# A change to a kernel

A Trainium2 kernel in raw Bass. Each change is traced through the code before it is run; then its result is given, and at the end why.

## The inputs

The reference program's inputs, by name, type and shape:

~~~text
x: float32 [4, 256, 256]
ctx_512: float32 [4, 256, 64]
L0_attn_Wq: float32 [256, 256]
L0_attn_Wk: float32 [256, 64]
L0_attn_Wv: float32 [256, 64]
L0_attn_Wo: float32 [256, 256]
L0_xattn_Wq: float32 [256, 256]
L0_xattn_Wkv_expand: float32 [512, 64]
L0_xattn_Wout: float32 [256, 256]
L0_ffn_gate_w: float32 [8, 256]
L0_ffn_w_gate: float32 [8, 256, 176]
L0_ffn_w_up: float32 [8, 256, 176]
L0_ffn_w_down: float32 [8, 176, 256]
L0_ffn_sw_gate: float32 [256, 176]
L0_ffn_sw_up: float32 [256, 176]
L0_ffn_sw_down: float32 [176, 256]
~~~

## The kernel

This version passes the check below. Parts that the changes do not touch are left out, as marked.

~~~python
from contextlib import ExitStack
import concourse.bass as bass
from concourse import mybir
ALU = mybir.AluOpType
ACT = mybir.ActivationFunctionType
F32 = mybir.dt.float32
BF16 = mybir.dt.bfloat16
I32 = mybir.dt.int32
U32 = mybir.dt.uint32
AX = mybir.AxisListType
P = 128
B, S, E = 4, 256, 256
T = B * S
NT = T // P
KC = E // P
H1, G1, D1 = 32, 8, 8
H2, D2, LAT = 16, 16, 64
HG = 4
NX, F = 8, 176
FT = (NX + 1) * F
FC = (FT + P - 1) // P
FCR = NX * F // P
FL = FT - (FC - 1) * P
DOWN_CUT = FC // 2
PARTS = 3
Q_PART = (0, 1, 2, 0, 1, 0)
K_PART = (0, 0, 0, 1, 1, 2)
STACK = len(Q_PART)
ROWS = STACK * 16
EPS = 1e-5
RSQRT_GUESS = 0x5F3759DF
NEWTON = 3
NBANK = 8
NPLACE = 3
N_WEIGHTS = 6
MISC = NBANK - 1
VBANK = 6
GROUPS = [(0, b, g) for b in range(B) for g in range(G1)] + [(1, b, g) for b in range(B) for g in range(H2 // HG)]
PER = (G1, H2 // HG)
DH = (D1, D2)
NK = (G1, H2)
NH = (H1, H2)
class Timeline:
    def __init__(self):
        self.pass1, self.pass2 = {}, {}
        self.items = {}
        self.chain = {}
        for b in range(1, B):
            s = PER[0] * (b - 1)
            for i, kind in enumerate(("q1", "k1", "v1")):
                self.add(s + i, 1, (kind, b))
            self.slow_split(s + 1, "q1", b)
            self.hook(s + 2, "split", "k1", b)
            self.hook(s + 3, "stack_first", b)
        for b in range(B):
            s = (PER[0] * b + 5) if b < 2 else PER[0] * b + 3
            self.add(s, 1, ("k2", b))
            self.slow_split(s + 1, "k2", b)
            self.add(s + 1, 1, ("v2", b))
        for i in range(N_WEIGHTS):
            self.hook(PER[0] + 3 + 2 * i, "weights", i)
        ready = {(0, b): 0 for b in range(B)}
        p1 = p2 = -1
        n = 0
        while n < len(GROUPS):
            a, b, _ = GROUPS[n]
            for i in range(PER[a]):
                p1 = max(p1 + 1, ready[a, b])
                self.pass1[p1] = n + i
            self.add(p1 + 1, 1, ("neg", a, b))
            self.hook(p1 + 1, "negmax", a, b)
            p2 = max(p2, p1 + 2)
            for i in range(PER[a]):
                p2 = p2 + 1
                self.pass2[p2] = n + i
                if i % HG == HG - 1:
                    self.hook(p2 + 1, "put", n + i - HG + 1)
            s = p2 + 1
            i = B * a + b + NPLACE
            if B <= i < 2 * B:
                self.hook(s, "stack_k2", i - B)
            self.hook(s, "fetch", a, b)
            self.hook(s + 3, "scale", a, b)
            self.add(s + 4, 0, ("out", a, b))
            self.hook(s + 4, "stats", a + 1, b)
            self.hook(s + 5, "norm", a + 1, b)
            self.add(s + 6, 1, ("turn", a + 1, b))
            if a == 0:
                self.add(s + 7, 1, ("q2", b))
                self.hook(s + 8, "split", "q2", b)
                ready[1, b] = s + 10
            else:
                self.add(s + 7, 1, ("router", b))
                self.hook(s + 8, "gates_a", b)
                self.hook(s + 9, "gates_b", b)
                self.add(s + 10, 1, ("gates", b))
            n += PER[a]
        self.attn_steps = p2 + 2
        self.moe0 = self.attn_steps
        self.steps = self.moe0 + 2 * FC + 1
    def slow_split(self, s, *piece):
        self.hook(s, "rest", *piece)
        self.hook(s, "middle", *piece)
        self.hook(s + 1, "split", *piece)
    def hook(self, s, *what):
        self.chain.setdefault(s, []).append(what)
    def add(self, s, slot, what):
        self.items.setdefault((s, slot), []).append(what)
def rsqrt_steps(eng, link, y, v, t, done=None):
    for k in range(NEWTON):
        link(eng.tensor_tensor(t, y, y, ALU.mult))
        link(eng.tensor_tensor(t, t, v, ALU.mult))
        link(eng.tensor_scalar(t, t, -0.5, 1.5, ALU.mult, ALU.add))
        last = eng.tensor_tensor(y, y, t, ALU.mult)
        if done is None or k < NEWTON - 1:
            link(last)
        else:
            last.then_inc(done, 1)
def decoder_kernel(nc, x, w_first, w_small, w_latent, w_up, w_down, w_down_last, out):
    line = Timeline()
    with ExitStack() as stack:
        def sb(name, shape, dt=F32):
            return stack.enter_context(nc.sbuf_tensor(name, shape, dt))
        def sem(name):
            return stack.enter_context(nc.semaphore(name))
        def sems(name, n):
            return [sem(f"{name}{i}") for i in range(n)]
        def scratch(name, shape, dt):
            return nc.dram_tensor(name, shape, dt, kind="Internal").ap()
        q_dram = [scratch(f"q_parts{a}", (PARTS, E, T), BF16) for a in range(2)]
        k_dram = [scratch(f"k_parts{a}", (STACK, NK[a] * DH[a], T), BF16) for a in range(2)]
        o_dram = [scratch(f"o_raw{a}", (DH[a] + 1, NH[a], T), F32) for a in range(2)]
        ps = stack.enter_context(nc.psum_tensor("ps", [P, NBANK, 512], F32))
        psb = ps[:, :, :].bitcast(BF16)
        res = sb("res", [P, NT, E])
        xnT = sb("xnT", [P, KC, T])
        stats = sb("stats", [P, 4, 2, 6])
        mean_var = sb("mean_var", [P, 4, 2, 2])
        var_eps = sb("var_eps", [P, 4, 2])
        rstd = sb("rstd", [P, 4, 2])
        newton = sb("newton", [P, 4, 2])
        w_small_s = sb("w_small_s", [P, KC, 3 * E + NX])
        wo_s = [w_small_s[:, :, 0:E], w_small_s[:, :, 2 * E:3 * E]]
        wq2 = w_small_s[:, :, E:2 * E]
        gate_T = w_small_s[:, :, 3 * E:3 * E + NX]
        up_s = sb("up_s", [P, 2, KC, FT])
        down = sb("down", [P, FC, E])
        NQKV = E + 2 * G1 * D1
        shared = sb("shared", [P, 5 * 512])
        wqkv = shared[:, 0:KC * NQKV].rearrange("p (c n) -> p c n", c=KC)
        latent = shared[0:LAT, KC * NQKV:KC * NQKV + T + 2 * E]
        wkv2 = latent[:, 0:2 * E]
        ctx_T = latent[:, 2 * E:2 * E + T]
        silu = shared[:, 0:2 * 512].rearrange("p (c n) -> p c n", c=2)
        hidden = shared[:, 2 * 512:4 * 512].rearrange("p (c n) -> p c n", c=2)
        mid = shared[:, 4 * 512:5 * 512]
        ident = sb("ident", [P, P])
        identb = sb("identb", [P, P], BF16)
        mask = sb("mask", [P, P], BF16)
        ones = sb("ones", [PARTS, S], BF16)
        select = sb("select", [PARTS * NX, NX * F], BF16)
        number = sb("number", [P, NX])
        q_stack = sb("q_stack", [ROWS + PARTS, H1, NPLACE, S], BF16)
        k_stack = sb("k_stack", [ROWS + PARTS, H2, NPLACE, S], BF16)
        NPB = 2
        exact = sb("exact", [P, NPB, KC, S])
        parts = sb("parts", [P, NPB, PARTS, KC, S], BF16)
        v_s = [sb("v0", [P, NT, G1 * (D1 + 1) + 32]), sb("v1", [P, NT, H2 * (D2 + 1) + 32])]
        v_head = [v_s[a][:, :, 0:(G1, H2)[a] * (DH[a] + 1)].rearrange("p t (h d) -> p t h d", d=DH[a] + 1)
                  for a in range(2)]
        rowmax = sb("rowmax", [P, 2, 2 * H1])
        neg_rest = sb("neg_rest", [P, 2, 2 * H1])
        neg_parts = sb("neg_parts", [P, 2, PARTS, 2 * H1], BF16)
        neg_T = sb("neg_T", [H1, 2, PARTS, S], BF16)
        probs = sb("probs", [P, 2, 3, 512])
        xn_first = probs[:, :, :, :].rearrange("p a b c -> p (a b c)")[:, 0:B * 2 * E]\
            .rearrange("p (b h e) -> p b h e", b=B, h=2)
        xn = sb("xn", [P, 2, E])
        NRAW = 2 * HG
        o_raw = sb("o_raw", [P, NRAW, S])
        o_T = sb("o_T", [P, KC, S])
        r_T = sb("r_T", [P, S])
        logits = sb("logits", [P, 2, NX])
        shifted = sb("shifted", [P, 2, NX])
        expd = sb("expd", [P, 2, NX])
        prob = sb("prob", [P, 2, NX])
        small = sb("small", [P, 4, 2])
        top = sb("top", [P, 2, 8])
        top_at = sb("top_at", [P, 2, 8], U32)
# ... lines 190 to 227 left out
        s_raw = sem("o_raw_copied")
        s_put = sems("o_raw_stored", len(GROUPS) // HG)
        s_vones = sem("v_ones_set")
        s_oT = sem("o_T_loaded")
# ... lines 232 to 246 left out
        def linker(eng, s):
            count = [0]
            def link(ins, n=1):
                count[0] += n
                ins.then_inc(s, n)
                eng.wait_ge(s, count[0])
                return ins
            return link
# ... lines 255 to 259 left out
        def by_pool(piece):
            return piece[0] == "k2" or (piece[0] == "q1" and piece[1] > 0)
# ... lines 262 to 264 left out
        split_no = [splitter[:i + 1].count(splitter[i]) for i in range(len(pieces))]
        n_stores = {"q1": KC, "q2": KC, "k1": PARTS, "k2": PARTS * KC}
        def stores_until(i):
            return sum(n_stores[pieces[k][0]] for k in range(i % NPB, i + 1, NPB))
        def chains(kind):
            found = [w[1:] for s in range(line.steps) for w in line.chain.get(s, []) if w[0] == kind]
            return {w: i for i, w in enumerate(found)}
        order = {k: chains(k) for k in ("negmax", "scale", "gates_a", "gates_b")}
        norm_of = {(0, b): b for b in range(B)} | {w: B + i for w, i in chains("norm").items()}
        NORM_ORDER = {k: ab for ab, k in norm_of.items()}
        last_group = {GROUPS[n][:2]: n for n in range(len(GROUPS))}
        def head_slots(n):
            a, _, g = GROUPS[n]
            return slice(g, H1, G1) if a == 0 else slice(HG * g, HG * g + HG)
        def place_of(a, b):
            return (B * a + b) % NPLACE
        block = stack.enter_context(nc.Block())
        @block.sync
        def _(sp):
            def load_x(b):
                sp.dma_start(res[:, 2 * b:2 * b + 2, :], x[b].rearrange("(h p) e -> p h e", p=P)).then_inc(s_x[b], 16)
# ... lines 286 to 292 left out
            for place in range(NPLACE):
                sp.dma_start(k_stack[ROWS:ROWS + PARTS, :, place, :],
                             ones[:, None, :].to_broadcast([PARTS, H2, S])).then_inc(s_ones, 16)
            def store_parts(piece):
                kind, b = piece
                i = piece_of[piece]
                a = 0 if kind in ("q1", "k1") else 1
                dram = (q_dram if kind[0] == "q" else k_dram)[a]
                rows = min(P, dram.shape[1])
                buf = i % NPB
                sp.wait_ge(s_split[splitter[i]], split_no[i])
                for c in range(dram.shape[1] // rows):
# ... lines 305 to 308 left out
                    for part in range(PARTS):
                        slots = [j for j in range(STACK) if K_PART[j] == part]
                        sp.dma_start(dst[:, slots[0]:slots[-1] + 1, :],
                                     parts[0:rows, buf, part, c, :][:, None, :].to_broadcast([rows, len(slots), S]))\
                          .then_inc(s_parts_out[buf], 16)
            def stored(piece):
                i = piece_of[piece]
                sp.wait_ge(s_parts_out[i % NPB], 16 * stores_until(i))
            def place_free(a, b):
                i = B * a + b - NPLACE
                if i >= 0:
                    sp.wait_ge(s_p2, 2 * last_group[i // B, i % B] + 2)
            def load_q(a, b):
                d = DH[a]
                tok = slice(b * S, b * S + S)
                r = 0
                for n in range(PARTS, 0, -1):
                    sp.dma_start(q_stack[r:r + n * d, 0:NH[a], place_of(a, b), :],
                                 q_dram[a][0:n, :, tok].rearrange("j (d h) t -> (j d) h t", d=d))\
                      .then_inc(s_qst[a][b], 16)
                    r += n * d
            def load_k(a, b):
                d = DH[a]
                sp.dma_start(k_stack[0:STACK * d, 0:NK[a], place_of(a, b), :],
                             k_dram[a][:, :, b * S:b * S + S].rearrange("j (d h) t -> (j d) h t", d=d))\
                  .then_inc(s_kst[a][b], 16)
            def stack_first(b):
                stored(("q1", b))
                place_free(0, b)
                sp.wait_ge(s_qzero, min(b + 1, NPLACE))
                load_q(0, b)
                stored(("k1", b))
                sp.wait_ge(s_kzero, 1)
                load_k(0, b)
# ... lines 343 to 345 left out
            for s in range(line.steps):
                for what, *arg in line.chain.get(s, []):
                    if what == "split":
                        store_parts(tuple(arg))
                        if arg[0] == "q2":
                            b = arg[1]
                            stored(("q2", b))
                            place_free(1, b)
                            load_q(1, b)
                    if what == "weights":
                        i, = arg
                        if i < 2 * KC:
                            w, c = divmod(i, KC)
                            sp.dma_start(up_s[:, w, c, :], w_up[:, w, c, :]).then_inc(s_moe, 16)
                        elif i < 2 * KC + 1:
                            sp.dma_start(down[:, 0:DOWN_CUT, :], w_down[:, 0:DOWN_CUT, :]).then_inc(s_moe, 16)
                            sp.wait_ge(s_const, 1)
                            for p in range(1, PARTS):
                                sp.dma_start(select[NX * p:NX * p + NX, :], select[0:NX, :]).then_inc(s_sel, 16)
                        else:
                            sp.dma_start(down[:, DOWN_CUT:FC - 1, :], w_down[:, DOWN_CUT:FC - 1, :])\
                              .then_inc(s_moe, 16)
                            sp.dma_start(down[0:FL, FC - 1, :], w_down_last).then_inc(s_moe, 16)
                    if what == "stack_first":
                        stack_first(*arg)
                    if what == "stack_k2":
                        b, = arg
                        stored(("k2", b))
                        place_free(1, b)
                        load_k(1, b)
                    if what == "put":
                        n0, = arg
                        a, b, g0 = GROUPS[n0]
                        d = DH[a]
                        tok = slice(b * S, b * S + S)
                        sp.wait_ge(s_raw, n0 + HG)
                        for j in range(HG):
                            hs = slice(G1 * j + g0, G1 * j + g0 + HG) if a == 0 else slice(j, H2, HG)
                            sp.dma_start(o_dram[a][:, hs, tok],
                                         o_raw[32 * j:32 * j + d + 1, n0 % NRAW:n0 % NRAW + HG, :])\
                              .then_inc(s_put[n0 // HG], 16)
                    if what == "negmax":
                        a, b = arg
                        i = order["negmax"][a, b]
                        sp.wait_ge(s_item, number_of["neg", a, b] + 1)
                        for p in range(PARTS):
                            sp.dma_start(q_stack[ROWS + p:ROWS + p + 1, 0:NH[a], place_of(a, b), :],
                                         neg_T[0:NH[a], i % 2, p, :]).then_inc(s_nst[a][b], 16)
                    if what == "fetch":
                        a, b = arg
                        i = order["scale"][a, b]
                        d = DH[a]
                        tok = slice(b * S, b * S + S)
                        for n0 in range(last_group[a, b] + 1 - PER[a], last_group[a, b], HG):
                            sp.wait_ge(s_put[n0 // HG], 16 * HG)
                        if i >= 1:
                            sp.wait_ge(s_scaled, i)
                            sp.wait_ge(s_mm, number_of["out", (i - 1) // B, (i - 1) % B] + 1)
                        sp.dma_start(r_T[:, :], o_dram[a][d:d + 1, :, tok].to_broadcast([d // KC, NH[a], S]))\
                          .then_inc(s_rT, 16)
                        sp.dma_start(o_T[:, :, :], o_dram[a][0:d, :, tok].rearrange("(c d) h t -> (d h) c t", c=KC))\
                          .then_inc(s_oT, 16)
                if s in (line.moe0 + FC, line.moe0 + 2 * FC):
                    hf = 0 if s == line.moe0 + FC else 1
                    for k in range(2):
                        sp.wait_ge(s_y, 2 * hf + k + 1)
                        sp.dma_start(out[2 * hf + k].rearrange("(h p) e -> p h e", p=P),
                                     res[:, 4 * hf + 2 * k:4 * hf + 2 * k + 2, :]).then_inc(s_out, 16)
            sp.wait_ge(s_out, 16 * B)
        def piece_views(piece):
            i = piece_of[piece]
            rows, chunks = (G1 * D1, 1) if piece[0] == "k1" else (P, KC)
            return exact[0:rows, i % NPB, 0:chunks, :], *(parts[0:rows, i % NPB, j, 0:chunks, :]
                                                          for j in range(PARTS))
        def split(eng, link, piece):
            r, hi, mid_, lo = piece_views(piece)
            eng.wait_ge(s_item, number_of[piece] + 1)
            link(eng.tensor_tensor(r, r, hi, ALU.subtract))
            link(eng.tensor_copy(mid_, r))
            eng.tensor_tensor(lo, r, mid_, ALU.subtract).then_inc(s_split[0], 1)
        @block.gpsimd
        def _(pool):
            link = linker(pool, seq_p)
            link(pool.memset(ident[:, :], 0.0))
            pool.affine_select(out=ident[:, :], in_=ident[:, :], compare_op=ALU.not_equal, fill=1.0, base=0,
                               pattern=[[-1, P]], channel_multiplier=1).then_inc(s_ident, 1)
            pool.memset(ones[:, :], 1.0).then_inc(s_onesrow, 1)
            pool.memset(v_s[0][:, :, :], 1.0).then_inc(s_vones, 1)
            pool.memset(k_stack[0:ROWS, 0:G1, :, :].bitcast(U32), 0).then_inc(s_kzero, 1)
            pool.memset(q_stack[0:ROWS, :, 0, :].bitcast(U32), 0).then_inc(s_qzero, 1)
            pool.wait_ge(s_ident, 1)
            pool.tensor_copy(identb[:, :], ident[:, :])
            link(pool.memset(mask[:, :], 0.0))
            pool.affine_select(out=mask[:, :], in_=mask[:, :], compare_op=ALU.is_ge, fill=-1e30, base=0,
# ... lines 440 to 450 left out
            for s in range(line.steps):
                if s in line.pass2:
                    n = line.pass2[s]
                    for u, count in ((0, 2 * n + 1), (2, 2 * n + 2)):
                        blk = probs[:, n % 2, u, :].rearrange("p (h q) -> p h q", h=HG)
                        pool.wait_ge(s_exp, count)
                        pool.affine_select(out=blk, in_=blk, compare_op=ALU.is_ge, fill=0.0, base=0,
                                           pattern=[[0, HG], [1, P]], channel_multiplier=-1).then_inc(s_keep, 1)
                for what, *arg in line.chain.get(s, []):
                    piece = tuple(arg)
                    if what == "rest":
                        r, hi, _, _ = piece_views(piece)
                        pool.wait_ge(s_item, number_of[piece] + 1)
                        pool.tensor_tensor(r, r, hi, ALU.subtract).then_inc(s_rest, 1)
                    if what == "split" and by_pool(piece):
                        r, _, mid_, lo = piece_views(piece)
                        pool.wait_ge(s_middle, split_no[piece_of[piece]])
                        pool.tensor_tensor(lo, r, mid_, ALU.subtract).then_inc(s_split[1], 1)
                    if what == "stats":
                        k = norm_of[piece]
                        pool.wait_ge(s_stats, k - B + 1)
# ... lines 472 to 474 left out
        def _(act):
            def copy(dst, src, scale=None):
                return act.activation(dst, src, ACT.Copy, scale=scale) if scale else act.copy(dst, src)
            def copy_item(it):
                if it[0] == "out":
                    return
                k = number_of[it]
                bank = k % NBANK if k < len(first) else MISC
                act.wait_ge(s_mm, k + 1)
                kind = it[0]
                if kind == "turn":
                    b = it[2]
                    last = copy(xnT[:, :, b * S:b * S + S], ps[:, bank, :].rearrange("p (c t) -> p c t", c=KC))
                elif kind in ("q1", "q2", "k1", "k2"):
                    i = piece_of[it]
                    buf = i % NPB
                    rows, chunks = (G1 * D1, 1) if kind == "k1" else (P, KC)
                    scale = {"q1": D1 ** -0.5, "q2": D2 ** -0.5}.get(kind)
                    if i >= NPB:
                        j = i - NPB
                        act.wait_ge(s_split[splitter[j]], split_no[j])
                        act.wait_ge(s_parts_out[buf], 16 * stores_until(j))
                    src = ps[0:rows, bank, 0:chunks * S].rearrange("p (c t) -> p c t", c=chunks)
                    copy(exact[0:rows, buf, 0:chunks, :], src, scale)
                    last = copy(parts[0:rows, buf, 0, 0:chunks, :], src, scale)
                elif kind == "v1":
                    b = it[1]
                    act.wait_ge(s_vones, 1)
                    last = copy(v_head[0][:, 2 * b:2 * b + 2, :, 0:D1],
                                ps[:, bank, 0:2 * G1 * D1].rearrange("p (t g d) -> p t g d", t=2, d=D1))
                elif kind == "v2":
                    b = it[1]
                    act.wait_ge(s_vones, 2)
                    last = copy(v_head[1][:, 2 * b:2 * b + 2, :, 0:D2],
                                ps[:, bank, :].rearrange("p (t h d) -> p t h d", t=2, d=D2))
                elif kind == "neg":
                    a, b = it[1:]
                    i = order["negmax"][a, b]
                    if i >= 2:
                        a0, b0 = (i - 2) // B, (i - 2) % B
                        act.wait_ge(s_nst[a0][b0], 16 * PARTS)
                    last = copy(neg_T[0:NH[a], i % 2, :, :],
                                psb[0:NH[a], bank, 0:PARTS * S].rearrange("p (j t) -> p j t", j=PARTS))
                elif kind == "router":
                    last = copy(logits[:, :, :], ps[:, bank, 0:2 * NX].rearrange("p (t e) -> p t e", t=2))
                else:
                    b = it[1]
                    last = copy(gates_T[:, b * S:b * S + S], psb[0:PARTS * NX, bank, 0:S])
                last.then_inc(s_item, 1)
            for it in first:
                copy_item(it)
            for s in range(line.steps):
                for it in line.items.get((s, 0), []):
                    copy_item(it)
                n = line.pass2.get(s)
                if n is not None:
                    act.wait_ge(s_p2, 2 * n + 1)
                    if n >= 2:
                        act.wait_ge(s_pv, n - 1)
                    act.activation(probs[:, n % 2, 0, :], ps[:, 3, :], ACT.Exp).then_inc(s_exp, 1)
                for it in line.items.get((s, 1), []):
                    copy_item(it)
                if n is not None:
                    act.wait_ge(s_p2, 2 * n + 2)
                    act.activation(probs[:, n % 2, 1:3, :], ps[:, 4:6, :], ACT.Exp).then_inc(s_exp, 1)
                before = line.pass2.get(s - 1)
                if before is not None:
                    act.wait_ge(s_pv, before + 1)
                    if before >= NRAW:
                        act.wait_ge(s_put[(before - NRAW) // HG], 16 * HG)
                    copy(o_raw[:, before % NRAW, :], ps[:, VBANK, 0:S]).then_inc(s_raw, 1)
                c = s - line.moe0
                if 0 <= c < 2 * FC:
                    rows = FL if c % FC == FC - 1 else P
                    act.wait_ge(s_g, c + 1)
                    if c >= 2:
                        act.wait_ge(s_h, c - 1)
                    act.activation(silu[0:rows, c % 2, :], ps[0:rows, c % 2, :], ACT.Silu).then_inc(s_silu, 1)
                for what, *arg in line.chain.get(s, []):
                    if what == "middle":
                        piece = tuple(arg)
                        r, _, mid_, _ = piece_views(piece)
                        act.wait_ge(s_rest, split_no[piece_of[piece]])
                        copy(mid_, r).then_inc(s_middle, 1)
                    if what == "gates_a":
                        act.wait_ge(s_ga, order["gates_a"][tuple(arg)] + 1)
                        act.activation(expd[:, :, :], shifted[:, :, :], ACT.Exp).then_inc(s_gexp, 1)
        @block.vector
        def _(dve):
            link = linker(dve, seq_v)
            def variance(k, b):
                for h in range(2):
                    last = dve.bn_stats(stats[:, k % 4, h, :], res[:, 2 * b + h, :])
                link(last)
                for h in range(2):
                    last = dve.bn_aggr(mean_var[:, k % 4, h, :], stats[:, k % 4, h, :])
                link(last)
                link(dve.tensor_scalar(var_eps[:, k % 4, :], mean_var[:, k % 4, :, 1], EPS, None, ALU.add))
            def guess(v, y):
                link(dve.tensor_scalar(y.bitcast(I32), v.bitcast(I32), 1, None, ALU.arith_shift_right))
                return dve.tensor_scalar(y.bitcast(I32), y.bitcast(I32), -1, RSQRT_GUESS, ALU.mult, ALU.add)
            def rsqrt(k0, k1):
                v, y, t = (z[:, k0:k1, :] for z in (var_eps, rstd, newton))
                link(guess(v, y))
                rsqrt_steps(dve, link, y, v, t)
            def normed(k, b, dst):
                for h in range(2):
                    last = dve.tensor_scalar(dst[:, h, :], res[:, 2 * b + h, :], mean_var[:, k % 4, h, 0:1],
                                             rstd[:, k % 4, h:h + 1], ALU.subtract, ALU.mult)
                last.then_inc(s_xn, 1)
            def gates(b):
                i = order["gates_b"][b,]
                total, inv, den, rden = (small[:, k, :] for k in range(4))
                dve.wait_ge(s_gexp, i + 1)
                link(dve.tensor_reduce(total, expd[:, :, :], AX.X, ALU.add))
                link(dve.reciprocal(inv, total))
                link(dve.tensor_tensor(prob[:, :, :], expd[:, :, :], inv[:, :, None].to_broadcast([P, 2, NX]),
                                       ALU.mult))
                for h in range(2):
# ... lines 594 to 596 left out
                link(dve.tensor_copy(top_f[:, :, :], top_at[:, :, 0:2]))
                link(dve.tensor_tensor(den, top[:, :, 0], top[:, :, 1], ALU.add))
                link(dve.reciprocal(rden, den))
                link(dve.tensor_tensor(top_w[:, :, :], top[:, :, 0:2], rden[:, :, None].to_broadcast([P, 2, 2]),
                                       ALU.mult))
                for h in range(2):
                    for k, gate in enumerate((gate0, gate1)):
                        link(dve.tensor_scalar(gate[:, h, :], number[:, :], top_f[:, h, k:k + 1],
                                               top_w[:, h, k:k + 1], ALU.is_equal, ALU.mult))
                link(dve.tensor_tensor(gate0[:, :, :], gate0[:, :, :], gate1[:, :, :], ALU.add))
                hi, mi, lo = (gate_parts[:, :, j, :] for j in range(PARTS))
                link(dve.tensor_copy(hi, gate0[:, :, :]))
# ... lines 609 to 619 left out
            normed(1, 1, xn_first[:, 1])
            split(dve, link, ("q1", 0))
            split(dve, link, ("k1", 0))
            for b in range(2, B):
                normed(b, b, xn_first[:, b])
            for s in range(line.steps):
                for what, *arg in line.chain.get(s, []):
                    if what == "negmax":
                        a, b = arg
                        i = order["negmax"][a, b]
                        w = 2 * NH[a]
                        m, r = rowmax[:, i % 2, 0:w], neg_rest[:, i % 2, 0:w]
                        hi, mi, lo = (neg_parts[:, i % 2, j, 0:w] for j in range(PARTS))
# ... lines 633 to 637 left out
                        dve.tensor_tensor(lo, r, mi, ALU.subtract).then_inc(s_neg, 1)
                    if what == "scale":
                        a, b = arg
                        i = order["scale"][a, b]
                        dve.wait_ge(s_rT, 16 * (i + 1))
                        link(dve.reciprocal(r_T[:, :], r_T[:, :]))
                        dve.wait_ge(s_oT, 16 * (i + 1))
                        dve.tensor_tensor(o_T[:, :, :], o_T[:, :, :], r_T[:, None, :].to_broadcast([P, KC, S]),
                                          ALU.mult).then_inc(s_scaled, 1)
                    if what == "split" and not by_pool(tuple(arg)):
                        split(dve, link, tuple(arg))
                    if what == "stats":
                        a, b = arg
                        k = norm_of[a, b]
                        i = number_of["out", a - 1, b]
                        dve.wait_ge(s_mm, i + 1)
                        tiles = res[:, 2 * b:2 * b + 2, :]
                        dve.tensor_tensor(tiles, tiles, ps[:, MISC, :].rearrange("p (h e) -> p h e", h=2), ALU.add)\
                           .then_inc(s_item, 1)
                        dve.wait_ge(s_item, i + 1)
                        variance(k, b)
                        guess(var_eps[:, k % 4, :], rstd[:, k % 4, :]).then_inc(s_stats, 1)
                    if what == "norm":
# ... lines 661 to 663 left out
                        if k > B:
                            dve.wait_ge(s_mm, number_of[("turn",) + NORM_ORDER[k - 1]] + 1)
                        normed(k, b, xn)
                    if what == "gates_a":
                        b, = arg
                        dve.wait_ge(s_item, number_of["router", b] + 1)
                        link(dve.tensor_reduce(small[:, 0, :], logits[:, :, :], AX.X, ALU.max))
                        dve.tensor_tensor(shifted[:, :, :], logits[:, :, :],
# ... lines 672 to 705 left out
                if c in (FC, 2 * FC):
                    hf = c // FC - 1
                    dve.wait_ge(s_down, FC * (hf + 1))
                    for k in range(2):
                        tiles = res[:, 4 * hf + 2 * k:4 * hf + 2 * k + 2, :]
                        dve.tensor_tensor(tiles, ps[:, 5 + k, :].rearrange("p (t e) -> p t e", t=2), tiles,
                                          ALU.add).then_inc(s_y, 1)
        @block.tensor
        def _(pe):
            def mm(dst, lhsT, rhs, start=True, stop=True):
                return pe.matmul(dst, lhsT, rhs, start=start, stop=stop)
            def item(it):
# ... lines 718 to 733 left out
                elif kind in ("q1", "q2", "k1"):
                    b = it[1]
                    pe.wait_ge(s_item, number_of["turn", 1 if kind == "q2" else 0, b] + 1)
                    w, m, c0 = {"q1": (wqkv, P, 0), "k1": (wqkv, G1 * D1, E), "q2": (wq2, P, 0)}[kind]
                    for n in range(1 if kind == "k1" else KC):
# ... lines 739 to 767 left out
                elif kind == "out":
                    _, a, b = it
                    pe.wait_ge(s_scaled, order["scale"][a, b] + 1)
                    for h in range(2):
                        for c in range(KC):
                            last = mm(dst[:, E * h:E * h + E], o_T[:, c, P * h:P * h + P], wo_s[a][:, c, :],
                                      c == 0, c == KC - 1)
                elif kind == "router":
                    b = it[1]
                    pe.wait_ge(s_item, number_of["turn", 2, b] + 1)
                    for h in range(2):
                        t = 2 * b + h
# ... lines 780 to 782 left out
                else:
                    b = it[1]
                    pe.wait_ge(s_gp, order["gates_b"][b,] + 1)
                    for h in range(2):
                        last = pe.transpose(psb[0:PARTS * NX, bank, P * h:P * h + P],
# ... lines 788 to 803 left out
            def scores_exp(n, blocks):
# ... lines 805 to 807 left out
                for bank, qb, kb in blocks:
                    q = q_stack[0:rows, head_slots(n), place, P * qb:P * qb + P]
                    if a == 0:
                        last = mm(ps[:, bank, :], k_stack[0:rows, g, place, P * kb:P * kb + P], q)
                        continue
                    for j, h in enumerate(range(H1)[head_slots(n)]):
                        last = mm(ps[:, bank, P * j:P * j + P], k_stack[0:rows, h, place, P * kb:P * kb + P],
                                  q_stack[0:rows, h, place, P * qb:P * qb + P])
                last.then_inc(s_p2, 1)
            def weigh(n):
                a, b, g = GROUPS[n]
                d = DH[a] + 1
                pe.wait_ge(s_keep, 2 * n + 2)
                if n >= 1:
                    pe.wait_ge(s_raw, n)
                heads = [g if a == 0 else h for h in range(H1)[head_slots(n)]]
                for kb in range(2):
                    for j, h in enumerate(heads):
                        last = mm(ps[32 * j:32 * j + 32, VBANK, P * kb:S],
                                  v_s[a][:, 2 * b + kb, d * h:d * h + 32],
                                  probs[:, n % 2, 2 * kb:2, P * j:P * j + P] if kb == 0 else
                                  probs[:, n % 2, 2, P * j:P * j + P], kb == 0, kb == 1)
                last.then_inc(s_pv, 1)
# ... lines 831 to 839 left out
            for s in range(line.steps):
                for it in line.items.get((s, 0), []):
                    item(it)
                m, n, before = line.pass1.get(s), line.pass2.get(s), line.pass2.get(s - 1)
                if m is not None:
                    a, b, g = GROUPS[m]
# ... lines 846 to 864 left out
                if n is not None:
                    if n >= 1:
                        pe.wait_ge(s_exp, 2 * n)
                    scores_exp(n, [(4, 1, 0), (5, 1, 1)])
                if before is not None:
                    weigh(before)
                c = s - line.moe0
                if c == 0:
# ... lines 873 to 875 left out
                if 0 <= c < 2 * FC:
                    hf, fc = divmod(c, FC)
                    m = FL if fc == FC - 1 else P
                    if fc == 0:
                        pe.wait_ge(s_item, number_of["gates", 2 * hf + 1] + 1)
                    tok = slice(512 * hf, 512 * hf + 512)
                    if c >= 2:
                        pe.wait_ge(s_h, c - 1)
                    for w, bank, done in ((up_s[:, 0], 0, s_g), (up_s[:, 1], 2, s_u)):
                        for k in range(KC):
                            last = mm(ps[0:m, bank + c % 2, :], w[:, k, P * fc:P * fc + m], xnT[:, k, tok],
                                      k == 0, k == KC - 1)
                        last.then_inc(done, 1)
                    if fc < FCR:
                        if c >= 1:
                            pe.wait_ge(s_h, c)
                        mm(ps[:, 4, :], select[:, P * fc:P * fc + P], gates_T[:, tok]).then_inc(s_e, 1)
                if 1 <= c <= 2 * FC:
                    hf, fc = divmod(c - 1, FC)
                    r = FL if fc == FC - 1 else P
                    pe.wait_ge(s_h, c)
                    if fc == 0 and hf == 1:
                        pe.wait_ge(s_y, 2)
                    for t in range(4):
                        last = pe.matmul(ps[:, 5 + t // 2, E * (t % 2):E * (t % 2) + E],
                                         hidden[0:r, (c - 1) % 2, P * t:P * t + P], down[0:r, fc, :],
                                         start=fc == 0 and t % 2 == 0, stop=fc == FC - 1,
                                         skip_group_check=True)
                    last.then_inc(s_down, 1)
def by_dim(w, heads):
    return w.reshape(w.shape[0], heads, -1).transpose(0, 2, 1).reshape(w.shape[0], -1)
def rows_on_partitions(w):
    return w.reshape(-1, P, w.shape[1]).transpose(1, 0, 2)
def kernel(x, ctx_512, L0_attn_Wq, L0_attn_Wk, L0_attn_Wv, L0_attn_Wo, L0_xattn_Wq, L0_xattn_Wkv_expand,
           L0_xattn_Wout, L0_ffn_gate_w, L0_ffn_w_gate, L0_ffn_w_up, L0_ffn_w_down, L0_ffn_sw_gate, L0_ffn_sw_up,
           L0_ffn_sw_down):
    import numpy as np
    import concourse.bacc as bacc
    from concourse.bass_utils import run_bass_kernel_spmd
    (x, ctx, wq, wk, wv, wo, xwq, xwkv, xwo, gate_w, w_gate, w_up, w_down, sw_gate, sw_up, sw_down) = (
        np.asarray(a) for a in (
            x, ctx_512, L0_attn_Wq, L0_attn_Wk, L0_attn_Wv, L0_attn_Wo, L0_xattn_Wq, L0_xattn_Wkv_expand,
            L0_xattn_Wout, L0_ffn_gate_w, L0_ffn_w_gate, L0_ffn_w_up, L0_ffn_w_down, L0_ffn_sw_gate, L0_ffn_sw_up,
            L0_ffn_sw_down))
    first = np.concatenate([by_dim(wq, H1), by_dim(wk, G1), wv], 1)
    small = np.concatenate([by_dim(wo.T, H1).T, by_dim(xwq.T, H2), by_dim(xwo, H2).T, gate_w.T], 1)
    latent = np.concatenate([by_dim(xwkv[0:E].T, H2), xwkv[E:2 * E].T, ctx.reshape(T, LAT).T], 1)
    ups = [np.concatenate([w.transpose(1, 0, 2).reshape(E, NX * F), one], 1)
           for w, one in ((w_gate, sw_gate), (w_up, sw_up))]
    downs = np.concatenate([w_down.reshape(NX * F, E), sw_down], 0)
    cut = (FC - 1) * P
    arrays = {
        "x": x,
        "w_first": rows_on_partitions(first),
        "w_small": rows_on_partitions(small),
        "w_latent": latent,
        "w_up": np.stack([rows_on_partitions(w) for w in ups], 1),
        "w_down": rows_on_partitions(downs[0:cut]),
        "w_down_last": downs[cut:FT],
    }
    nc = bacc.Bacc("TRN2", target_bir_lowering=False, num_devices=1)
    given, args = {}, []
    for name, a in arrays.items():
        given[f"in_{name}"] = a = np.ascontiguousarray(a)
        args.append(nc.dram_tensor(f"in_{name}", a.shape, mybir.dt.from_np(a.dtype), kind="ExternalInput").ap())
    args.append(nc.dram_tensor("out", (B, S, E), F32, kind="ExternalOutput").ap())
    decoder_kernel(nc, *args)
    r = run_bass_kernel_spmd(nc, [given], core_ids=[0])
    return r.results[0]["out"]
~~~

## The check

Each version is built for the chip and then run in the instruction-level simulator with its race detector on. The run must end, and the outputs must be finite and agree with the reference within bounds. A version can fail by a data race, a semaphore race, a deadlock, NaN or inf, wrong values, a read of memory that it has not written, or a refusal by the build. The simulator fills memory that was never written with NaN and refuses most reads of bytes that still belong to an earlier tile.

## Change 1, to the kernel above

~~~diff
--- before.py
+++ after.py
@@ -46,14 +46,14 @@
         self.items = {}
         self.chain = {}
         for b in range(1, B):
-            s = PER[0] * (b - 1)
+            s = PER[0] * (b - 1) + 1
             for i, kind in enumerate(("q1", "k1", "v1")):
                 self.add(s + i, 1, (kind, b))
             self.slow_split(s + 1, "q1", b)
             self.hook(s + 2, "split", "k1", b)
             self.hook(s + 3, "stack_first", b)
         for b in range(B):
-            s = (PER[0] * b + 5) if b < 2 else PER[0] * b + 3
+            s = PER[0] * b + 5
             self.add(s, 1, ("k2", b))
             self.slow_split(s + 1, "k2", b)
             self.add(s + 1, 1, ("v2", b))
@@ -79,21 +79,21 @@
             i = B * a + b + NPLACE
             if B <= i < 2 * B:
                 self.hook(s, "stack_k2", i - B)
-            self.hook(s, "fetch", a, b)
-            self.hook(s + 3, "scale", a, b)
-            self.add(s + 4, 0, ("out", a, b))
-            self.hook(s + 4, "stats", a + 1, b)
-            self.hook(s + 5, "norm", a + 1, b)
-            self.add(s + 6, 1, ("turn", a + 1, b))
+            self.hook(s + 1, "fetch", a, b)
+            self.hook(s + 4, "scale", a, b)
+            self.add(s + 5, 0, ("out", a, b))
+            self.hook(s + 5, "stats", a + 1, b)
+            self.hook(s + 6, "norm", a + 1, b)
+            self.add(s + 7, 0, ("turn", a + 1, b))
             if a == 0:
-                self.add(s + 7, 1, ("q2", b))
-                self.hook(s + 8, "split", "q2", b)
-                ready[1, b] = s + 10
+                self.add(s + 8, 0, ("q2", b))
+                self.hook(s + 9, "split", "q2", b)
+                ready[1, b] = s + 12
             else:
-                self.add(s + 7, 1, ("router", b))
-                self.hook(s + 8, "gates_a", b)
-                self.hook(s + 9, "gates_b", b)
-                self.add(s + 10, 1, ("gates", b))
+                self.add(s + 8, 0, ("router", b))
+                self.hook(s + 9, "gates_a", b)
+                self.hook(s + 10, "gates_b", b)
+                self.add(s + 11, 0, ("gates", b))
             n += PER[a]
         self.attn_steps = p2 + 2
         self.moe0 = self.attn_steps
@@ -129,7 +129,7 @@
             return nc.dram_tensor(name, shape, dt, kind="Internal").ap()
         q_dram = [scratch(f"q_parts{a}", (PARTS, E, T), BF16) for a in range(2)]
         k_dram = [scratch(f"k_parts{a}", (STACK, NK[a] * DH[a], T), BF16) for a in range(2)]
-        o_dram = [scratch(f"o_raw{a}", (DH[a] + 1, NH[a], T), F32) for a in range(2)]
+        o_dram = [scratch(f"o_raw{a}", (B, DH[a] + 1, NH[a], S), F32) for a in range(2)]
         ps = stack.enter_context(nc.psum_tensor("ps", [P, NBANK, 512], F32))
         psb = ps[:, :, :].bitcast(BF16)
         res = sb("res", [P, NT, E])
@@ -377,13 +377,11 @@
                         n0, = arg
                         a, b, g0 = GROUPS[n0]
                         d = DH[a]
-                        tok = slice(b * S, b * S + S)
                         sp.wait_ge(s_raw, n0 + HG)
-                        for j in range(HG):
-                            hs = slice(G1 * j + g0, G1 * j + g0 + HG) if a == 0 else slice(j, H2, HG)
-                            sp.dma_start(o_dram[a][:, hs, tok],
-                                         o_raw[32 * j:32 * j + d + 1, n0 % NRAW:n0 % NRAW + HG, :])\
-                              .then_inc(s_put[n0 // HG], 16)
+                        sp.dma_start(
+                            o_dram[a][b].rearrange("d (j g) t -> j d g t", j=HG)[:, :, g0:g0 + HG, :],
+                            o_raw[:, n0 % NRAW:n0 % NRAW + HG, :].rearrange("(j r) g t -> j r g t", j=HG)[:, 0:d + 1])\
+                          .then_inc(s_put[n0 // HG], 16)
                     if what == "negmax":
                         a, b = arg
                         i = order["negmax"][a, b]
@@ -395,15 +393,14 @@
                         a, b = arg
                         i = order["scale"][a, b]
                         d = DH[a]
-                        tok = slice(b * S, b * S + S)
                         for n0 in range(last_group[a, b] + 1 - PER[a], last_group[a, b], HG):
-                            sp.wait_ge(s_put[n0 // HG], 16 * HG)
+                            sp.wait_ge(s_put[n0 // HG], 16)
                         if i >= 1:
                             sp.wait_ge(s_scaled, i)
                             sp.wait_ge(s_mm, number_of["out", (i - 1) // B, (i - 1) % B] + 1)
-                        sp.dma_start(r_T[:, :], o_dram[a][d:d + 1, :, tok].to_broadcast([d // KC, NH[a], S]))\
+                        sp.dma_start(r_T[:, :], o_dram[a][b, d:d + 1].to_broadcast([d // KC, NH[a], S]))\
                           .then_inc(s_rT, 16)
-                        sp.dma_start(o_T[:, :, :], o_dram[a][0:d, :, tok].rearrange("(c d) h t -> (d h) c t", c=KC))\
+                        sp.dma_start(o_T[:, :, :], o_dram[a][b, 0:d].rearrange("(c d) h t -> (d h) c t", c=KC))\
                           .then_inc(s_oT, 16)
                 if s in (line.moe0 + FC, line.moe0 + 2 * FC):
                     hf = 0 if s == line.moe0 + FC else 1
@@ -541,7 +538,7 @@
                 if before is not None:
                     act.wait_ge(s_pv, before + 1)
                     if before >= NRAW:
-                        act.wait_ge(s_put[(before - NRAW) // HG], 16 * HG)
+                        act.wait_ge(s_put[(before - NRAW) // HG], 16)
                     copy(o_raw[:, before % NRAW, :], ps[:, VBANK, 0:S]).then_inc(s_raw, 1)
                 c = s - line.moe0
                 if 0 <= c < 2 * FC:
@@ -918,7 +915,8 @@
             L0_xattn_Wout, L0_ffn_gate_w, L0_ffn_w_gate, L0_ffn_w_up, L0_ffn_w_down, L0_ffn_sw_gate, L0_ffn_sw_up,
             L0_ffn_sw_down))
     first = np.concatenate([by_dim(wq, H1), by_dim(wk, G1), wv], 1)
-    small = np.concatenate([by_dim(wo.T, H1).T, by_dim(xwq.T, H2), by_dim(xwo, H2).T, gate_w.T], 1)
+    strips = xwo.reshape(E, H2 // HG, HG, D2).transpose(0, 2, 1, 3).reshape(E, E)
+    small = np.concatenate([by_dim(wo.T, H1).T, by_dim(xwq.T, H2), by_dim(strips, H2).T, gate_w.T], 1)
     latent = np.concatenate([by_dim(xwkv[0:E].T, H2), xwkv[E:2 * E].T, ctx.reshape(T, LAT).T], 1)
     ups = [np.concatenate([w.transpose(1, 0, 2).reshape(E, NX * F), one], 1)
            for w, one in ((w_gate, sw_gate), (w_up, sw_up))]
~~~

### Trace

1. The hunks, in order.
- Timeline, first half: q1/k1/v1 of b≥1 start at `PER[0] * (b - 1) + 1`; k2/v2 start at `PER[0] * b + 5` for every b.
- Timeline, second half: fetch, scale, out, stats and norm move one step later. turn, q2, router and gates move from slot 1 to slot 0 of the following step. `ready[1, b]` becomes s + 12. The MISC bank, s_item and the parts buffers depend on this order.
- `o_dram` becomes (B, d+1, heads, S).
- "put": four DMAs become one, with a source that splits o_raw's partitions as `(j r)`. s_put now totals 16 instead of 64.
- "fetch": waits for 16 and uses the new DRAM indices.
- ACT waits for 16 on s_put.
- Host: the third weight in `small` is permuted through `strips`.

2. Timeline by hand.
- Layer 0: pass1 runs at 0-7, 8-15, 16-23, 24-31. Pass2 runs at 10-17, 18-25, 26-33, 34-41. So s = 18, 26, 34, 42 and ready[1, b] = 30, 38, 46, 54.
- Layer 1: pass1 runs at 32-35, 38-41, 46-49, 54-57. neg falls at 36, 42, 50, 58. Pass2 runs at 42-45, 46-49, 52-55, 60-63. So s = 46, 50, 56, 64.
- moe0 = 65, and FC = 13.

3. Are inputs stacked before pass1?
- q1/k1 of b=1 are at 1 and 2, split at 3, stacked at 4; pass1 starts at 8. For b=3 they are stacked at 20, where `place_free(0, 3)` waits for s_p2 ≥ 16. That is group 7, at step 17, before pass1 at 24.
- q2 items fall at 26, 34, 42, 50 and their splits at 27, 35, 43, 51. The pass1 runs that need them start at 32, 38, 46, 54.
- k2 items fall at 5, 13, 21, 29; stack_k2 runs at 26, 34, 42, 46.
- Layer 1 places are 1, 2, 0, 1, freed by groups 15, 23, 31, 35 at steps 25, 33, 41, 45. None is loaded earlier, by `sp.wait_ge(s_p2, 2 * last_group[...] + 2)`.

4. Can the two parts buffers deadlock? The item order from these steps is q1 and k1 of the next batch, then k2 of the current one, and so on, then q2_0 (26), k2_3 (29), q2_1 (34), q2_2 (42), q2_3 (50). The old steps give the same relative order. k2_0 at 5 waits for q1_1, which Pool splits at 3 and SP stores at 3. q2_0 waits for k1_3, split at 19. q2_1 waits for q2_0, split at 27. Each wait in `if i >= NPB` points to an earlier step on every engine. The definition of `pieces` is left out.

5. Do slot-0 items wait for something later?
- out at s+5 needs scale at s+4, which needs fetch at s+1. turn at s+7 needs norm at s+6. q2 and router at s+8 need turn. gates at s+11 needs gates_b at s+10.
- Step 57 holds gates b0 then turn b1, in insertion order; DVE runs gates_b then norm at 56.
- Step 61 holds gates b1 then out b2; DVE runs gates_b then scale at 60.
- At 51, SP's fetch (1,1) waits for out (1,0), issued by PE at 51 after DVE's scale at 50. Nothing in that chain needs SP's step 51. No cycle appears; part of `item` is left out.

6. MoE overlap. Batch 3 has out at 69, turn 71, router 72, gates 75. The second half starts at 65 + 13 = 78, and PE waits on `number_of["gates", 2 * hf + 1]`. The first half needs gates b1, at 61. The turn at 71 writes xnT tokens 768-1023, while that half reads tokens 0-511. The items use bank 7; the printed MoE uses banks 0-6. `shared` loses its last latent reader with v2_3 at 30. This place is closed.

7. Does v_s arrive before weigh, which has no direct wait on it? v1_3 is at 19 and used from 35; v2_3 is at 30 and used from 61. The printed later items have dependency waits on s_item, such as q2's on its turn. The s_item counts for turn (1,1) and later lie above these copies, so a counted wait covers them. PE passes one such wait (q2_1 at 34) before weigh at 35.

8. Counts of s_put. One DMA with `.then_inc(s_put[n0 // HG], 16)` gives 16. Both readers, fetch and ACT, now wait for 16. Each of the twelve semaphores receives one DMA, so no other increment can satisfy its wait. The Trainium skill says a DMA's data has landed at the full 16.
- Source: SP waits for s_raw ≥ n0 + 4.
- Reuse: ACT's group 8 waits for s_put[0], group 12 for s_put[1]. Put 0 is at step 14 and ACT's copy of group 8 at 19.

9. Head order. Layer 0: strip j of group g is head 8j + g, and `d (j g) t` with 32 heads gives slot 8j + g. At g0 = 0 and 4, four slots are taken, disjoint. Layer 1: strip j of group g is head 4g + j, now stored at slot 4j + g. `strips` turns xwo's columns (g, j, d) into (j, g, d), so slot 4j + g meets head 4g + j. `by_dim` then makes rows dim-major, matching `(c d) h t -> (d h) c t`. This agrees.

10. Fetch shapes. r_T takes [4, 32, 256] or [8, 16, 256], which is 128 × 256 in both layers. o_T's source has d stride heads·256 and h stride 256, so `(d h)` merges into one step of 256. All slots 0..heads−1 and rows 0..d are written by the puts of that batch before the waits end.

11. Is the new SBUF source legal? `o_raw[...].rearrange("(j r) g t -> j r g t", j=HG)[:, 0:d + 1]` has dim 0 stepping 32 partitions and dim 1 stepping one partition. Logically it names partitions 32j + r, r ≤ d, exactly the old four slices, and the sizes (4, 9 or 17, 4, 256) match the destination. ACT has written every named row (it copies all 128).
 The Trainium skill's DMA page warns about precisely this form: it builds and runs, but on the chip the DGE takes the partition only from dim 0. Row r would then be read r·8192 bytes further along partition 32j, in o_T and beyond. On silicon this is a real fault. The check here runs in the simulator, and the SBUF page says the flat indexing of an access pattern reads such a step as a move to another partition. The same warning says the form builds. Under that reading the bytes are the intended ones; under the chip's reading the run would touch foreign or unwritten bytes. The printed lines do not say which the simulator follows, so this stays open.

12. Weighing. Schedule, semaphores, places, head order and weights all close. The only serious risk is the put source of step 11. If the check models chip addressing, the first sign would be a read outside o_raw's own data. If it follows the pattern's flat partition indexing, `[:, 0:d + 1]` names only rows that `sp.wait_ge(s_raw, n0 + HG)` covers. The forecast is a narrow pass.

Verdict before the run: it passes the check (chance of passing: 57 in 100).

### Result

The version was refused by the build.

~~~text
AssertionError: Cannot rearrange SBTensorHandle or PSumTensorHandle across different partitions
  line 940, in kernel: decoder_kernel(nc, *args)
  line 282, in decoder_kernel: @block.sync
  line 383, in _: o_raw[:, n0 % NRAW:n0 % NRAW + HG, :].rearrange("(j r) g t -> j r g t", j=HG)[:, 0:d + 1])\
~~~

## Trying a fix

The message refuses to rearrange an SBUF tensor across partitions; its line 383 is the new "put" source, `rearrange("(j r) g t -> j r g t", j=HG)`. That splits 128 partitions into four strips of 32, so two dimensions step partitions, the form step 11 suspected but expected to build. A repair must keep partitions in one dimension: one DMA per strip, from `o_raw[32 * j:32 * j + d + 1, ...]`, into slots `PER[a] * j + g0` onward of batch b. That is 8j + g0 in layer 0 and 4j in layer 1, as the new layout and `strips` need. Four DMAs add 64 to each s_put, so both waits for 16 must return to `16 * HG`. Splitting on the DRAM side alone, with `o_dram` holding only d + 1 rows, cannot cure the source.

~~~diff
--- before.py
+++ after.py
@@ -379,8 +379,9 @@
                         d = DH[a]
                         sp.wait_ge(s_raw, n0 + HG)
-                        sp.dma_start(
-                            o_dram[a][b].rearrange("d (j g) t -> j d g t", j=HG)[:, :, g0:g0 + HG, :],
-                            o_raw[:, n0 % NRAW:n0 % NRAW + HG, :].rearrange("(j r) g t -> j r g t", j=HG)[:, 0:d + 1])\
-                          .then_inc(s_put[n0 // HG], 16)
+                        for j in range(HG):
+                            h0 = PER[a] * j + g0
+                            sp.dma_start(o_dram[a][b, :, h0:h0 + HG, :],
+                                         o_raw[32 * j:32 * j + d + 1, n0 % NRAW:n0 % NRAW + HG, :])\
+                              .then_inc(s_put[n0 // HG], 16)
                     if what == "negmax":
                         a, b = arg
@@ -395,5 +396,5 @@
                         d = DH[a]
                         for n0 in range(last_group[a, b] + 1 - PER[a], last_group[a, b], HG):
-                            sp.wait_ge(s_put[n0 // HG], 16)
+                            sp.wait_ge(s_put[n0 // HG], 16 * HG)
                         if i >= 1:
                             sp.wait_ge(s_scaled, i)
@@ -539,5 +540,5 @@
                     act.wait_ge(s_pv, before + 1)
                     if before >= NRAW:
-                        act.wait_ge(s_put[(before - NRAW) // HG], 16)
+                        act.wait_ge(s_put[(before - NRAW) // HG], 16 * HG)
                     copy(o_raw[:, before % NRAW, :], ps[:, VBANK, 0:S]).then_inc(s_raw, 1)
                 c = s - line.moe0
~~~

Every put source now names one contiguous partition range, and source and destination are both (d + 1, 4, 256). The slots are disjoint and cover 32 heads in layer 0 and 16 in layer 1. Fetch and ACT wait for all 64 increments of a semaphore that only these four DMAs raise. The build stopped before the moved timeline ran, so a semaphore race or deadlock in left-out lines could still appear; the printed order of items shows none. A pass is likely. Chance of passing: 85 in 100.

The patched version passed the check.

The run confirms the whole patch in the check; it was not run on a chip. It cures the fault: each source is one partition range, and both `16 * HG` waits match four DMAs. It gives up the merge of four puts into one and keeps the batch-major `o_dram`, the moved timeline and `strips`. No run tested a wait alone. No other printed SBUF rearrange splits or merges the partition axis.

## Why change 1 failed

The deciding rule is the builder's own: a `rearrange` of an SBUF tensor may not split its partition axis over two dimensions. It is applied while `@block.sync` is traced, at the first "put", before the trailing `[:, 0:d + 1]` slice. The DRAM destination's split of heads raised nothing, since no partition axis is involved.

The Trainium skill's SBUF page gives the ground: an operand's partitions come from dim 0 alone. Its DMA page says that such an access pattern builds and runs but is misaddressed; this rearrange call is refused before that can happen.

Before the change, the loop over `j` protected these lines: each DMA sliced `o_raw[32 * j:32 * j + d + 1, ...]`, so its partitions were one range in dim 0.

On a chip. The build refuses this version, so no program exists and nothing reaches a chip.

The trace in hindsight. Step 11 found the place and the two-dimensional partition step, then went wrong in what it drew from "The same warning says the form builds." The page does say so, but step 11 took a page's remark about access patterns as a promise that this `rearrange` call would be accepted. After that it weighed only two readings of the addresses, and step 12 left a build refusal out, though the check lists one.

The code gave a warning. Every printed rearrange of an SBUF tensor that the change left alone keeps `p` whole, such as `"p (c n) -> p c n"` and `"p a b c -> p (a b c)"`. The kernel's rearranges that split or merge a leading dimension, such as `"j (d h) t -> (j d) h t"`, act on DRAM. The removed loop also sliced `o_raw` once per `j`. With the SBUF page's dim-0 rule, the operand was suspect as a matter of form, whatever the simulator does with addresses.

The head order of step 9 holds and carries over to the patched version. The count of step 8 holds for one DMA per put; the patched version needs `16 * HG` again.

To carry over. When several DMAs over separate partition ranges are merged into one by rearranging an SBUF operand, check that its partition axis stays whole in dim 0; a `rearrange` that splits it is refused while the kernel is built.
